# A change to a kernel

A Trainium2 kernel in raw Bass. Each change is traced through the code before it is run; then its result is given, and at the end why.

## The inputs

From the reference program:

~~~python
kernel_name = 'mk_adaln_d2_jaxref_r8_c28d15'
~~~

The reference program's inputs, by name, type and shape:

~~~text
L0_attn_x: float32 [16, 256, 128]
L0_attn_Wg: float32 [1, 128]
L0_attn_bg: float32 [1]
L0_attn_Wout: float32 [128, 128]
L0_attn_bout: float32 [128]
L0_ffn_m1: float32 [128, 64]
L0_ffn_m2: float32 [64, 8, 64]
L0_ffn_mb: float32 [8, 64]
L0_ffn_w1: float32 [128, 8, 64]
L0_ffn_w2: float32 [64, 8, 128]
L0_ffn_b2: float32 [128]
L0_c: float32 [16, 128]
L0_wmod: float32 [128, 768]
L1_attn_wq: float32 [1024, 128]
L1_attn_wk: float32 [1024, 128]
L1_attn_wv: float32 [1024, 128]
L1_attn_wo: float32 [128, 1024]
L1_ffn_U1: float32 [128, 32]
L1_ffn_V1: float32 [32, 512]
L1_ffn_b1: float32 [512]
L1_ffn_U2: float32 [512, 32]
L1_ffn_V2: float32 [32, 128]
L1_ffn_b2: float32 [128]
L1_c: float32 [16, 128]
L1_wmod: float32 [128, 768]
~~~

## The kernel

This version passes the check below. Parts that the changes do not touch are left out, as marked.

~~~python
from contextlib import ExitStack
import numpy as np
import concourse.bass as bass
from concourse import mybir
ALU = mybir.AluOpType
ACT = mybir.ActivationFunctionType
AX_X = mybir.AxisListType.X
F32 = mybir.dt.float32
F32R = mybir.dt.float32r
BF16 = mybir.dt.bfloat16
P = 128
B, T, D = 16, 256, 128
NT = T // P
TILES = B * NT
F = 512
FC = F // P
GROUPS, PICK = 8, 64
H, DH = 16, 64
HALF = DH // 2
PAIRS = H // 2
EPS = 1e-5
ROOT_STEPS = 12
ROWS = F + 3 * D
ROWS_SPLIT = 8
SWAP = [(i + 16) % 32 for i in range(32)]
TURN_AT = 2
V_AT = PAIRS - 4
WIDE = 4
class Signal:
    def __init__(self, ctx, nc, name, per_batch):
        self.sem = ctx.enter_context(nc.semaphore(name))
        self.per = per_batch
    def nth(self, t, n):
        return t * self.per + (self.per + n)
    def before(self, t, n):
        return t * self.per + n
def program(nc, a, out):
    ctx = ExitStack()
    with ctx:
        def sb(name, shape, dt=F32):
            return ctx.enter_context(nc.sbuf_tensor(name, shape, dt))
        def sem(name):
            return ctx.enter_context(nc.semaphore(name))
        signals = []
        def sig(name, per):
            signals.append(Signal(ctx, nc, name, per))
            return signals[-1]
        bank = [ctx.enter_context(nc.psum_tensor(f"bank{i}", [P, 512], F32)) for i in range(8)]
        x = sb("x", [P, TILES, D])
# ... lines 50 to 111 left out
        gate_hi, gate_lo, gate_a, gate_b = (
            r[0:B, i, :].rearrange("b (l k d) -> b l k d", l=2, k=2) for r in (rope_a, rope_b) for i in range(2))
        nmax = sb("nmax", [P, 4, NT])
        rsum = sb("rsum", [P, 4, NT])
        inv = sb("inv", [P, 4, NT])
        qk = gates0[:, 0:2048].rearrange("p (b a t) -> p b a t", b=4, a=2)
        oT = gates0[:, 2048:2560].rearrange("p (b t) -> p b t", b=2)
        probs = hid_flat[:, 0:1536].rearrange("p (b k) -> p b k", b=4)
        probsT = hid_flat[:, 1536:3072].rearrange("p (b k) -> p b k", b=4)
        s_x = sem("x_loaded")
        s_mod = sem("modulation_weights_loaded")
        s_const = sem("constants_loaded")
        s_rows = sem("bias_rows_spread")
        s_w = [sem(f"attention_weights_loaded_{i}") for i in range(2)]
        s_out = sem("output_stored")
        pre_v = sem("prologue_vector")
        pre_s = sem("prologue_scalar")
        pre_t = sem("prologue_tensor")
        x_stats = sem("input_statistics")
        w_split = sem("attention_weight_split")
        w_in_split = sem("feed_forward_weight_split")
        st_v = sem("rstd_vector_step")
        st_s = sem("rstd_root")
        def phase(tag, **counts):
            return {k: sig(f"{tag}_{k}", v) for k, v in counts.items()}
        L1 = phase("scan", xn=WIDE, xT=WIDE, h=WIDE, z=WIDE, g=WIDE, keep=WIDE, gh=WIDE, scanned=WIDE,
                   y=WIDE, gated=WIDE, x=WIDE, stats=WIDE)
        L2 = phase("pick", xn=1, xT=1, h=1, hi=1, lo=1, logits=2, top=2, hits=2, hitsT_ps=1, hitsT=1,
                   first=1, picked=2, hidden=1, hid=2, y=1, gated=1, x=1, stats=1)
        L3 = phase("attn", xn=1, xT=1, h=1, hi=1, lo=1, v_ps=4, v=4, qk_ps=PAIRS, swapped=PAIRS, mul=PAIRS,
                   mul2=PAIRS, rope=PAIRS, s=H, nmax=H, exp=H, inv=PAIRS, scaled=H, pT_ps=H, pT=H,
                   oT_ps=PAIRS, oT=PAIRS, y_add=PAIRS, gated=1, x=1, stats=1)
        L3["y"] = L3["y_add"]
        L4 = phase("gelu", xn=WIDE, xT=WIDE, h=WIDE, up=WIDE, act=WIDE * FC, y=WIDE, gated=WIDE, x=WIDE)
        MODS = [(cT, a["cT"]), (wmod, a["wmod"])]
        CONSTS = [
            (ident, a["ident"]), (wg, a["wg"]), (woutT, a["woutT"]), (rows, a["rows"]),
            (m1T, a["m1T"]), (m2, a["m2"]), (u1T, a["u1T"]), (v1, a["v1"]), (u2T, a["u2T"]), (v2, a["v2"]),
            (first, a["first"]), (causal, a["causal"]),
            (w2, a["w2"]), (b1, a["b1"]), (rope_tab, a["rope"]), (woT, a["woT"]),
        ]
        def full(tensor):
            return tensor[tuple(slice(None) for _ in tensor.shape)]
        block = ctx.enter_context(nc.Block())
        @block.sync
        def _(sp):
            for s in signals:
                sp.sem_inc(s.sem, s.per)
            for dst, src in MODS:
                sp.dma_start(full(dst), src).then_inc(s_mod, 16)
            for i in range(2):
# ... lines 163 to 176 left out
        N_CONST = 16 * (len(CONSTS) + 2)
        def row_tiles(t):
            return x[:, bass.ds(t * NT, NT), :]
        def ahead(t, n):
            return not isinstance(t, int) or t + n < B
        def started(t, n):
            return not isinstance(t, int) or t >= n
        def neighbours(t, p):
            return t + p // PAIRS, p % PAIRS
        @block.vector
        def _(dve):
            dve.memset(ones3[:, :], 1.0).then_inc(pre_v, 1)
            dve.memset(inv[:, :, :], 1.0).then_inc(pre_v, 1)
            dve.wait_ge(pre_s, 1)
            dve.tensor_tensor(silu[:, :, :], cT[:, :, :], silu_e[:, :, :], ALU.mult).then_inc(pre_v, 1)
            dve.wait_ge(s_const, N_CONST)
            for i in range(3):
# ... lines 194 to 199 left out
            for l in range(2):
                for k in range(4):
                    dve.tensor_scalar(modT[:, l, k, :], bank[0][:, (l * 4 + k) * B:(l * 4 + k + 1) * B],
                                      float(k % 2), None, ALU.add).then_inc(pre_v, 1)
            raw = bank[1][0:B, :].rearrange("b (l k d) -> b l k d", l=2, k=2)
            dve.tensor_copy(gate_row[:, :, :, :], raw).then_inc(pre_v, 1)
            dve.wait_ge(pre_v, 17)
            dve.tensor_scalar(gate_hi, gate_row[:, :, :, :], 0.25, None, ALU.max).then_inc(pre_v, 1)
            dve.tensor_scalar(gate_lo, gate_row[:, :, :, :], -0.25, None, ALU.min).then_inc(pre_v, 1)
            dve.wait_ge(pre_v, 19)
            def flat(t):
                return t.rearrange("b l k d -> b (l k d)")
            dve.scalar_tensor_tensor(out=flat(gate_a), in0=flat(gate_row[:, :, :, :]), scalar=0.0,
                                     in1=flat(gate_hi), op0=ALU.is_ge, op1=ALU.mult).then_inc(pre_v, 1)
            dve.scalar_tensor_tensor(out=flat(gate_b), in0=flat(gate_row[:, :, :, :]), scalar=0.0,
                                     in1=flat(gate_lo), op0=ALU.is_lt, op1=ALU.mult).then_inc(pre_v, 1)
            dve.wait_ge(pre_v, 21)
            dve.tensor_tensor(flat(gate_row[:, :, :, :]), flat(gate_a), flat(gate_b), ALU.add).then_inc(pre_v, 1)
# ... lines 218 to 221 left out
            def finish_rstd(n):
                done = [ROOT_STEPS * n]
                def then(ins, wait=True):
                    ins.then_inc(st_v, 1)
                    done[0] += 1
                    if wait:
                        dve.wait_ge(st_v, done[0])
                then(dve.tensor_tensor(apart[:, :], stats[:, :, 1], stats[:, :, 4], ALU.subtract), False)
                then(dve.tensor_tensor(mean[:, :], stats[:, :, 1], stats[:, :, 4], ALU.add), False)
                then(dve.tensor_tensor(var[:, :], stats[:, :, 2], stats[:, :, 5], ALU.add))
                then(dve.scalar_tensor_tensor(out=apart[:, :], in0=apart[:, :], scalar=0.25, in1=apart[:, :],
                                              op0=ALU.mult, op1=ALU.mult), False)
                then(dve.tensor_scalar(var[:, :], var[:, :], 1.0 / D, EPS, ALU.mult, ALU.add))
                then(dve.tensor_scalar(mean[:, :], mean[:, :], 0.5, None, ALU.mult), False)
                then(dve.tensor_tensor(var[:, :], var[:, :], apart[:, :], ALU.add))
                dve.wait_ge(st_s, n + 1)
                then(dve.reciprocal(rstd[:, :], root[:, :]))
                then(dve.tensor_tensor(newton[:, :], var[:, :], rstd[:, :], ALU.mult))
                then(dve.tensor_tensor(newton[:, :], newton[:, :], rstd[:, :], ALU.mult))
                then(dve.tensor_scalar(newton[:, :], newton[:, :], -0.5, 1.5, ALU.mult, ALU.add))
                then(dve.tensor_tensor(rstd[:, :], rstd[:, :], newton[:, :], ALU.mult))
                assert done[0] == ROOT_STEPS * (n + 1)
            def normalise(S, t, w, row, nth):
                dve.wait_ge(S["xT"].sem, S["xT"].before(t, nth))
                for j in range(NT):
                    i = row * NT + j
                    last = dve.tensor_scalar(
                        xn[:, w, j, :], x[:, bass.ds(i, 1), :].rearrange("p o d -> p (o d)"),
                        mean[:, bass.ds(i, 1)], rstd[:, bass.ds(i, 1)], ALU.subtract, ALU.mult)
                last.then_inc(S["xn"].sem, 1)
            def modulate(S, t, w, row, nth, psum, l, k):
                dve.wait_ge(S["xT"].sem, S["xT"].nth(t, nth))
                dve.tensor_scalar(hT[:, w, :], psum[:, 0:T], modT[:, l, 2 * k + 1, bass.ds(row, 1)],
                                  modT[:, l, 2 * k, bass.ds(row, 1)], ALU.mult, ALU.add).then_inc(S["h"].sem, 1)
            def add_gated(S, t, w, row, nth, psum, l, k, with_stats=True, y=None):
                dve.wait_ge(S["y"].sem, S["y"].nth(t, y or nth))
                gate_bc = gate[:, l, k, bass.ds(row, 1), :].to_broadcast([P, NT, D])
                dve.tensor_tensor(step[:, w, :, :], psum.rearrange("p (j d) -> p j d", j=NT), gate_bc, ALU.mult)\
                   .then_inc(S["gated"].sem, 1)
                dve.wait_ge(S["gated"].sem, S["gated"].nth(t, nth))
                dve.tensor_tensor(row_tiles(row), row_tiles(row), step[:, w, :, :], ALU.add).then_inc(S["x"].sem, 1)
                if not with_stats:
                    return
                dve.wait_ge(S["x"].sem, S["x"].nth(t, nth))
                for j in range(NT):
                    i = row * NT + j
                    last = dve.bn_stats(stats[:, bass.ds(i, 1), :].rearrange("p o s -> p (o s)"),
                                        x[:, bass.ds(i, 1), :].rearrange("p o d -> p (o d)"))
                last.then_inc(S["stats"].sem, 1)
            def scan_ahead(t):
                for w in range(WIDE):
                    normalise(L1, t, w, t * WIDE + w, w + 1)
                for w in range(WIDE):
                    dve.wait_ge(L1["z"].sem, L1["z"].before(t, w + 1))
                    modulate(L1, t, w, t * WIDE + w, w + 1, bank[2 * w + 1], 0, 0)
            def scan_group(t, more):
                for w in range(WIDE):
                    dve.wait_ge(L1["g"].sem, L1["g"].nth(t, w + 1))
                    dve.wait_ge(L1["scanned"].sem, L1["scanned"].before(t, w + 1))
                    dve.tensor_scalar(keep[:, w, :], g[:, w, :], -1.0, 1.0, ALU.mult, ALU.add)\
                       .then_inc(L1["keep"].sem, 1)
                    dve.tensor_tensor(gh[:, w, :], g[:, w, :], hT[:, w, :], ALU.mult).then_inc(L1["gh"].sem, 1)
                    dve.wait_ge(L1["keep"].sem, L1["keep"].nth(t, w + 1))
                    dve.wait_ge(L1["gh"].sem, L1["gh"].nth(t, w + 1))
                    dve.wait_ge(L1["y"].sem, L1["y"].before(t, w + 1))
                    dve.tensor_tensor_scan(scanned[:, w, :], keep[:, w, :], gh[:, w, :], 0.0,
                                           ALU.mult, ALU.add).then_inc(L1["scanned"].sem, 1)
                if more:
                    scan_ahead(t + 1)
                for w in range(WIDE):
                    add_gated(L1, t, w, t * WIDE + w, w + 1, bank[2 * w][:, 0:T], 0, 0)
            finish_rstd(0)
            dve.wait_ge(pre_v, 16)
# ... lines 295 to 299 left out
            def find_hits(t, j):
                groups = bank[1 + j][:, :].rearrange("p (g k) -> p g k", g=GROUPS)
                dve.wait_ge(L2["logits"].sem, L2["logits"].nth(t, j + 1))
                dve.wait_ge(L2["hitsT_ps"].sem, L2["hitsT_ps"].before(t, 1))
                dve.tensor_reduce(top[:, j, :], groups, AX_X, ALU.max).then_inc(L2["top"].sem, 1)
                dve.wait_ge(L2["top"].sem, L2["top"].nth(t, j + 1))
                dve.tensor_tensor(hits[:, j, :].rearrange("p (g k) -> p g k", g=GROUPS), groups,
                                  top[:, j, :].unsqueeze(2).to_broadcast([P, GROUPS, PICK]),
                                  ALU.is_ge).then_inc(L2["hits"].sem, 1)
            def pick_row(t, par):
                if ahead(t, 1):
                    for j in range(NT):
                        find_hits(t + 1, j)
                for c2 in range(2):
                    dve.wait_ge(L2["hidden"].sem, L2["hidden"].nth(t, 1))
                    dve.wait_ge(L2["picked"].sem, L2["picked"].nth(t, c2 + 1))
                    if started(t, 2):
                        dve.wait_ge(L2["y"].sem, L2["y"].before(t - 1, 1))
                    dve.scalar_tensor_tensor(
                        out=hid[:, par, 2 * c2:2 * c2 + 2, :].rearrange("p c t -> p (c t)"),
                        in0=bank[6 + c2][:, :], scalar=0.0,
                        in1=picked[:, 2 * c2:2 * c2 + 2, :].rearrange("p c t -> p (c t)"),
                        op0=ALU.max, op1=ALU.mult).then_inc(L2["hid"].sem, 1)
                if ahead(t, 3):
                    normalise(L2, t + 3, 1 - par, t + 3, 1)
                if started(t, 1):
                    add_gated(L2, t - 1, 1 - par, t - 1, 1, bank[0][:, 0:T], 0, 1)
            finish_rstd(1)
            for t in range(3):
                normalise(L2, t, t % 2, t, 1)
            for j in range(NT):
                find_hits(0, j)
            pick_row(0, 0)
            pick_row(1, 1)
            with dve.Fori(1, B // 2 - 2) as i:
                pick_row(2 * i, 0)
                pick_row(2 * i + 1, 1)
            for t in range(B - 4, B):
                pick_row(t, t % 2)
            add_gated(L2, B - 1, 1, B - 1, 1, bank[0][:, 0:T], 0, 1)
            dve.wait_ge(L2["stats"].sem, L2["stats"].nth(B - 1, 1))
            def rotate_swap(t, p):
                dve.wait_ge(L3["qk_ps"].sem, L3["qk_ps"].nth(t, p + 1))
                was = neighbours(t - 1, p + PAIRS - 2)
                dve.wait_ge(L3["rope"].sem, L3["rope"].nth(was[0], was[1] + 1))
                dve.stream_shuffle(rope_s[:, p % 2, :], bank[p % 2][:, :], SWAP).then_inc(L3["swapped"].sem, 1)
            def rotate_cos(t, p):
                dve.tensor_tensor(rope_a[:, p % 2, :], bank[p % 2][:, :],
                                  rope_tab[:, 0:2, :].rearrange("p a t -> p (a t)"), ALU.mult)\
                   .then_inc(L3["mul"].sem, 1)
            def row_max(t, h):
                s = bank[2 + h % 2]
                dve.wait_ge(L3["s"].sem, L3["s"].nth(t, h + 1))
                was = t - 1 + (h + H - 4) // H, (h + H - 4) % H
                dve.wait_ge(L3["exp"].sem, L3["exp"].nth(was[0], was[1] + 1))
                dve.tensor_reduce(nmax[:, h % 4, 0:1], s[:, 0:P], AX_X, ALU.max, negate=True)
                dve.tensor_reduce(nmax[:, h % 4, 1:2], s[:, P:3 * P], AX_X, ALU.max, negate=True)\
                   .then_inc(L3["nmax"].sem, 1)
            def divide(t, p):
                pair = slice(2 * p % 4, 2 * p % 4 + 2)
                dve.wait_ge(L3["exp"].sem, L3["exp"].nth(t, 2 * p + 2))
                dve.reciprocal(inv[:, pair, :], rsum[:, pair, :]).then_inc(L3["inv"].sem, 1)
                dve.wait_ge(L3["inv"].sem, L3["inv"].nth(t, p + 1))
                for h in (2 * p, 2 * p + 1):
                    b = h % 4
                    dve.tensor_scalar(probs[:, b, 0:P], probs[:, b, 0:P], inv[:, b, 0:1], None, ALU.mult)
                    dve.tensor_scalar(probs[:, b, P:3 * P], probs[:, b, P:3 * P], inv[:, b, 1:2], None, ALU.mult)\
                       .then_inc(L3["scaled"].sem, 1)
            def turn_tiles(t, behind):
                dve.wait_ge(L3["lo"].sem, L3["lo"].before(t, 1))
                dve.wait_ge(L3["xT"].sem, L3["xT"].nth(t, 1))
                if behind:
                    dve.wait_ge(L3["pT"].sem, L3["pT"].nth(t - 1, 2 * TURN_AT + 2))
                for j in range(NT):
                    last = dve.tensor_scalar(hT[:, 0, j * P:(j + 1) * P], bank[4 + j][:, 3 * P:4 * P],
                                             modT[:, 1, 1, bass.ds(t, 1)], modT[:, 1, 0, bass.ds(t, 1)],
                                             ALU.mult, ALU.add)
                last.then_inc(L3["h"].sem, 1)
            def attend_row(t, par, more, start=False):
                def later(n):
                    row, pair = neighbours(t, p + n)
                    return [(row, pair)] if (more if p + n >= PAIRS else not start) else []
                for p in range(PAIRS):
                    for row, pair in later(1):
                        row_max(row, 2 * pair)
                    for row, pair in later(2):
                        rotate_cos(row, pair)
                    if more and p == TURN_AT - 1:
                        normalise(L3, t + 1, 0, t + 1, 1)
                    for row, pair in later(1):
                        row_max(row, 2 * pair + 1)
                    for row, pair in later(3):
                        rotate_swap(row, pair)
                    for row, pair in later(1):
                        divide(row, pair)
                    if not start and p == 0 and started(t, 1):
                        add_gated(L3, t - 1, 0, t - 1, 1, bank[7][:, 0:T], 1, 0, y=PAIRS)
                    if more and p == TURN_AT:
                        turn_tiles(t + 1, not start)
            finish_rstd(2)
            attend_row(-1, 1, True, start=True)
            attend_row(0, 0, True)
            attend_row(1, 1, True)
            with dve.Fori(1, B // 2 - 1) as i:
                attend_row(2 * i, 0, True)
                attend_row(2 * i + 1, 1, True)
            attend_row(B - 2, 0, True)
            attend_row(B - 1, 1, False)
            add_gated(L3, B - 1, 0, B - 1, 1, bank[7][:, 0:T], 1, 0, y=PAIRS)
            dve.wait_ge(L3["stats"].sem, L3["stats"].nth(B - 1, 1))
            def gelu_ahead(t):
                for w in range(WIDE):
                    normalise(L4, t, w, t * WIDE + w, w + 1)
            def gelu_group(t, more):
                for w in range(WIDE):
                    dve.wait_ge(L4["up"].sem, L4["up"].before(t, w + 1))
                    modulate(L4, t, w, t * WIDE + w, w + 1, bank[4 + w], 1, 1)
                if more:
                    gelu_ahead(t + 1)
                for w in range(WIDE):
                    add_gated(L4, t, w, t * WIDE + w, w + 1, bank[4 + w][:, 0:T], 1, 1, with_stats=False)
            finish_rstd(3)
            gelu_ahead(0)
# ... lines 423 to 426 left out
        def _(act):
# ... lines 428 to 444 left out
            def roots(n):
                act.wait_ge(st_v, ROOT_STEPS * n + 7)
                act.activation(root[:, :], var[:, :], ACT.Sqrt).then_inc(st_s, 1)
# ... lines 448 to 454 left out
            def modulate_split(t, par):
                act.wait_ge(L2["xT"].sem, L2["xT"].nth(t, 1))
                act.wait_ge(L2["lo"].sem, L2["lo"].before(t, 1))
                act.wait_ge(L2["hidden"].sem, L2["hidden"].before(t - 1, 1))
                shift, scale = modT[:, 0, 2, bass.ds(t, 1)], modT[:, 0, 3, bass.ds(t, 1)]
                act.activation(hT[:, 0, :], bank[0][:, 0:T], ACT.Identity, bias=shift, scale=scale)\
                   .then_inc(L2["h"].sem, 1)
                act.activation(h_hi[:, par, :], bank[0][:, 0:T], ACT.Identity, bias=shift, scale=scale)\
                   .then_inc(L2["hi"].sem, 1)
            def pick_row(t, par):
                act.wait_ge(L2["hitsT_ps"].sem, L2["hitsT_ps"].nth(t, 1))
                act.wait_ge(L2["first"].sem, L2["first"].before(t, 1))
                act.activation(hitsT[:, :, :].rearrange("p c t -> p (c t)"), bank[3][:, :].bitcast(BF16), ACT.Copy)\
                   .then_inc(L2["hitsT"].sem, 1)
                if ahead(t, 2):
                    modulate_split(t + 2, par)
                act.wait_ge(L2["first"].sem, L2["first"].nth(t, 1))
                for c2 in range(2):
                    act.wait_ge(L2["hid"].sem, L2["hid"].before(t, c2 + 1))
                    act.activation(picked[:, 2 * c2:2 * c2 + 2, :].rearrange("p c t -> p (c t)"),
                                   bank[4 + c2][:, :], ACT.Relu).then_inc(L2["picked"].sem, 1)
# ... lines 476 to 486 left out
            def v_out(t, u, par):
                act.wait_ge(L3["v_ps"].sem, L3["v_ps"].nth(t, u + 1))
                act.activation(val[:, par, u // 2, (u % 2) * 512:(u % 2 + 1) * 512], bank[u % 2][:, :], ACT.Copy)\
                   .then_inc(L3["v"].sem, 1)
            def probs_out(t, h):
                act.wait_ge(L3["pT_ps"].sem, L3["pT_ps"].nth(t, h + 1))
                was = neighbours(t - 1, h // 2 + PAIRS - 2)
                act.wait_ge(L3["oT_ps"].sem, L3["oT_ps"].nth(was[0], was[1] + 1))
                act.activation(probsT[:, h % 4, :], bank[4 + h % 2][:, 0:3 * P], ACT.Copy)\
                   .then_inc(L3["pT"].sem, 1)
            def exps(t, h):
                s = bank[2 + h % 2]
                act.wait_ge(L3["nmax"].sem, L3["nmax"].nth(t, h + 1))
                was = t - 1 + (h + H - 4) // H, (h + H - 4) % H
                act.wait_ge(L3["pT_ps"].sem, L3["pT_ps"].nth(was[0], was[1] + 1))
                act.activation(probs[:, h % 4, 0:P], s[:, 0:P], ACT.Exp, bias=nmax[:, h % 4, 0:1],
                               accum_out=rsum[:, h % 4, 0:1])
                act.activation(probs[:, h % 4, P:3 * P], s[:, P:3 * P], ACT.Exp, bias=nmax[:, h % 4, 1:2],
                               accum_out=rsum[:, h % 4, 1:2]).then_inc(L3["exp"].sem, 1)
            def heads_out(t, p):
                act.wait_ge(L3["oT_ps"].sem, L3["oT_ps"].nth(t, p + 1))
                was = neighbours(t - 1, p + PAIRS - 2)
                act.wait_ge(L3["y_add"].sem, L3["y_add"].nth(was[0], was[1] + 1))
                act.activation(oT[:, p % 2, :], bank[6][:, 0:T], ACT.Copy).then_inc(L3["oT"].sem, 1)
            def round_h(t, par):
                act.wait_ge(L3["h"].sem, L3["h"].nth(t, 1))
                act.wait_ge(L3["qk_ps"].sem, L3["qk_ps"].before(t, 1))
                act.activation(h_hi[:, par, :], hT[:, 0, :], ACT.Copy).then_inc(L3["hi"].sem, 1)
            def attend_row(t, par, more, start=False):
                for p in range(PAIRS):
                    if not start:
                        if p >= 1:
                            heads_out(t, p - 1)
                        elif started(t, 1):
                            heads_out(t - 1, PAIRS - 1)
                    if more and p == TURN_AT + 1:
                        round_h(t + 1, 1 - par)
                    for side in range(2):
                        if not start:
                            probs_out(t, 2 * p + side)
                        if not start and p + 1 < PAIRS:
                            exps(t, 2 * p + 2 + side)
                        if more and p == PAIRS - 1:
                            exps(t + 1, side)
                    if more and p >= V_AT:
                        v_out(t + 1, p - V_AT, 1 - par)
            attend_row(-1, 1, True, start=True)
            attend_row(0, 0, True)
            attend_row(1, 1, True)
            with act.Fori(1, B // 2 - 1) as i:
                attend_row(2 * i, 0, True)
                attend_row(2 * i + 1, 1, True)
            attend_row(B - 2, 0, True)
            attend_row(B - 1, 1, False)
            heads_out(B - 1, PAIRS - 1)
            roots(3)
            with act.Fori(0, B // WIDE) as t:
                for w in range(WIDE):
                    act.wait_ge(L4["y"].sem, L4["y"].before(t, w + 1))
                    act.wait_ge(L4["up"].sem, L4["up"].nth(t, w + 1))
                    for c in range(FC):
                        act.activation(hid[:, w, c, :], bank[2 * (w % 2) + c // 2][:, (c % 2) * T:(c % 2 + 1) * T],
                                       ACT.Gelu_apprx_tanh, bias=b1[:, c:c + 1]).then_inc(L4["act"].sem, 1)
        @block.gpsimd
        def _(pool):
# ... lines 552 to 566 left out
            with pool.Fori(0, B // 2) as i:
                for par in range(2):
# ... lines 569 to 571 left out
                    pool.tensor_tensor(h_lo[:, par, :], hT[:, 0, :], h_hi[:, par, :].bitcast(F32), ALU.subtract)\
                        .then_inc(L2["lo"].sem, 1)
            def rope(t, p):
                pool.wait_ge(L3["swapped"].sem, L3["swapped"].nth(t, p + 1))
                pool.tensor_tensor(rope_b[:, p % 2, :], rope_s[:, p % 2, :],
                                   rope_tab[:, 2:4, :].rearrange("p a t -> p (a t)"), ALU.mult)\
                    .then_inc(L3["mul2"].sem, 1)
                pool.wait_ge(L3["mul2"].sem, L3["mul2"].nth(t, p + 1))
                pool.wait_ge(L3["mul"].sem, L3["mul"].nth(t, p + 1))
                was = neighbours(t - 1, p + PAIRS - 4)
                pool.wait_ge(L3["s"].sem, L3["s"].nth(was[0], 2 * was[1] + 2))
                pool.tensor_tensor(qk[:, p % 4, :, :].rearrange("p a t -> p (a t)"), rope_a[:, p % 2, :],
                                   rope_b[:, p % 2, :], ALU.add).then_inc(L3["rope"].sem, 1)
            def split_h(t, par):
                pool.wait_ge(L3["h"].sem, L3["h"].nth(t, 1))
                pool.wait_ge(L3["hi"].sem, L3["hi"].nth(t, 1))
                pool.tensor_tensor(h_lo[:, par, :], hT[:, 0, :], h_hi[:, par, :].bitcast(F32), ALU.subtract)\
                    .then_inc(L3["lo"].sem, 1)
            def attend_row(t, par, more, start=False):
                for p in range(PAIRS):
                    if more and p == TURN_AT + 1:
                        split_h(t + 1, 1 - par)
                    if not start and p + 3 < PAIRS:
                        rope(t, p + 3)
                    if more and p + 3 >= PAIRS:
                        rope(t + 1, p + 3 - PAIRS)
            attend_row(-1, 1, True, start=True)
            attend_row(0, 0, True)
# ... lines 600 to 606 left out
        def _(pe):
# ... lines 608 to 625 left out
            for n in range(B):
# ... lines 627 to 635 left out
                last.then_inc(pre_t, 1)
            def to_d_major(S, t, w, nth, psum):
                pe.wait_ge(S["xn"].sem, S["xn"].nth(t, nth))
                for j in range(NT):
                    last = pe.transpose(psum[:, j * P:(j + 1) * P], xn[:, w, j, :], ident[:, :])
                last.then_inc(S["xT"].sem, 1)
            def bias(psum, k):
                return pe.matmul(psum, ones3[:, :], rows3[:, F + k * D:F + (k + 1) * D], start=False, stop=True)
            def scan_ahead(t):
                for w in range(WIDE):
                    pe.wait_ge(L1["g"].sem, L1["g"].before(t, w + 1))
                    to_d_major(L1, t, w, w + 1, bank[2 * w + 1])
            def scan_group(t, more):
                for w in range(WIDE):
                    pe.wait_ge(L1["h"].sem, L1["h"].nth(t, w + 1))
                    pe.matmul(bank[2 * w + 1][:, 0:T], wg[:, 0:1].to_broadcast([P, P]), hT[:, w, :],
                              start=True, stop=True).then_inc(L1["z"].sem, 1)
                for w in range(WIDE):
# ... lines 654 to 659 left out
                    last.then_inc(L1["y"].sem, 1)
                if more:
                    scan_ahead(t + 1)
            pe.wait_ge(pre_s, 1 + 3 + B)
# ... lines 664 to 668 left out
            def find_logits(t, par):
                pe.wait_ge(L2["hi"].sem, L2["hi"].nth(t, 1))
                pe.wait_ge(L2["lo"].sem, L2["lo"].nth(t, 1))
                for j in range(NT):
                    tok = slice(j * P, (j + 1) * P)
                    ps = bank[1 + j][:, :]
                    pe.wait_ge(L2["hits"].sem, L2["hits"].before(t, j + 1))
                    pe.matmul(ps, h_hi[:, par, tok], w_in_hi[:, 0:F], start=True, stop=False)
                    pe.matmul(ps, h_hi[:, par, tok], w_in_lo[:, 0:F], start=False, stop=False)
                    pe.matmul(ps, h_lo[:, par, tok], w_in_hi[:, 0:F], start=False, stop=False)
                    pe.matmul(ps, ones3[:, :], rows3[:, 0:F], start=False, stop=True)\
                      .then_inc(L2["logits"].sem, 1)
            def find_hidden(t, par):
                pe.wait_ge(L2["hid"].sem, L2["hid"].before(t, 2))
                for c in range(FC):
                    f = slice(F + c * P, F + (c + 1) * P)
                    ps = bank[6 + c // 2][:, (c % 2) * T:(c % 2 + 1) * T]
                    pe.matmul(ps, w_in_hi[:, f], h_hi[:, par, :], start=True, stop=False)
                    pe.matmul(ps, w_in_hi[:, f], h_lo[:, par, :], start=False, stop=False)
                    last = pe.matmul(ps, w_in_lo[:, f], h_hi[:, par, :], start=False, stop=True)
                last.then_inc(L2["hidden"].sem, 1)
            def pick_row(t, par):
                hits_ps = bank[3][:, :].bitcast(BF16)
                pe.wait_ge(L2["hitsT"].sem, L2["hitsT"].before(t, 1))
                for j in range(NT):
                    pe.wait_ge(L2["hits"].sem, L2["hits"].nth(t, j + 1))
                    for c in range(FC):
                        last = pe.transpose(hits_ps[:, c * T + j * P:c * T + (j + 1) * P],
                                            hits[:, j, c * P:(c + 1) * P], ident_bf[:, :])
                last.then_inc(L2["hitsT_ps"].sem, 1)
                if started(t, 2):
                    pe.wait_ge(L2["gated"].sem, L2["gated"].before(t - 1, 1))
                if ahead(t, 2):
                    to_d_major(L2, t + 2, par, 1, bank[0])
                if ahead(t, 1):
                    find_logits(t + 1, 1 - par)
                pe.wait_ge(L2["hitsT"].sem, L2["hitsT"].nth(t, 1))
                pe.wait_ge(L2["picked"].sem, L2["picked"].before(t, 2))
                for c in range(FC):
                    last = pe.matmul(bank[4 + c // 2][:, (c % 2) * T:(c % 2 + 1) * T], first_bf[:, :],
                                     hitsT[:, c, :], start=True, stop=True)
                last.then_inc(L2["first"].sem, 1)
                if started(t, 1):
                    feed_out(t - 1, 1 - par, t + 2)
                if ahead(t, 1):
                    find_hidden(t + 1, 1 - par)
            def feed_out(t, par, turned):
                turned = turned if ahead(turned, 0) else B - 1
                pe.wait_ge(L2["hi"].sem, L2["hi"].nth(turned, 1))
                pe.wait_ge(L2["hid"].sem, L2["hid"].nth(t, 2))
                for j in range(NT):
                    ps = bank[0][:, j * P:(j + 1) * P]
                    for c in range(FC):
                        pe.matmul(ps, hid[:, par, c, j * P:(j + 1) * P], w2[:, c, :], start=(c == 0), stop=False)
                    last = bias(ps, 1)
                last.then_inc(L2["y"].sem, 1)
            to_d_major(L2, 0, 0, 1, bank[0])
            pe.wait_ge(L2["hi"].sem, L2["hi"].nth(0, 1))
            to_d_major(L2, 1, 1, 1, bank[0])
            pe.wait_ge(w_in_split, 5)
            pe.wait_ge(L2["hi"].sem, L2["hi"].nth(1, 1))
            find_logits(0, 0)
            find_hidden(0, 0)
            pick_row(0, 0)
            pick_row(1, 1)
            with pe.Fori(1, B // 2 - 2) as i:
                pick_row(2 * i, 0)
                pick_row(2 * i + 1, 1)
            for t in range(B - 4, B):
                pick_row(t, t % 2)
            pe.wait_ge(L2["gated"].sem, L2["gated"].nth(B - 2, 1))
            feed_out(B - 1, 1, B - 1)
            def project_v(t, u, par):
                tok = slice(u // 2 * P, (u // 2 + 1) * P)
                cols = slice((u % 2) * 512, (u % 2 + 1) * 512)
                if u == 0:
                    pe.wait_ge(L3["lo"].sem, L3["lo"].nth(t, 1))
                was = neighbours(t - 1, u + V_AT + 2)
                pe.wait_ge(L3["mul"].sem, L3["mul"].nth(was[0], was[1] + 1))
                ps = bank[u % 2][:, :]
                pe.matmul(ps, h_hi[:, par, tok], w_hi[:, 2, cols], start=True, stop=False)
                pe.matmul(ps, h_hi[:, par, tok], w_lo[:, 2, cols], start=False, stop=False)
                pe.matmul(ps, h_lo[:, par, tok], w_hi[:, 2, cols], start=False, stop=True)\
                  .then_inc(L3["v_ps"].sem, 1)
            def project(t, p, par):
                was = neighbours(t - 1, p + PAIRS - 2)
                pe.wait_ge(L3["mul"].sem, L3["mul"].nth(was[0], was[1] + 1))
                if p < 4:
                    pe.wait_ge(L3["v"].sem, L3["v"].nth(t, p + 1))
                cols = slice(p * P, (p + 1) * P)
                for i in range(2):
                    ps = bank[p % 2][:, i * T:(i + 1) * T]
                    pe.matmul(ps, w_hi[:, i, cols], h_hi[:, par, :], start=True, stop=False)
                    pe.matmul(ps, w_hi[:, i, cols], h_lo[:, par, :], start=False, stop=False)
                    last = pe.matmul(ps, w_lo[:, i, cols], h_hi[:, par, :], start=False, stop=True)
                last.then_inc(L3["qk_ps"].sem, 1)
            def scores(t, h):
                p, side = h // 2, slice((h % 2) * DH, (h % 2 + 1) * DH)
                pe.wait_ge(L3["rope"].sem, L3["rope"].nth(t, p + 1))
                was = t - 1 + (h + H - 2) // H, (h + H - 2) % H
                pe.wait_ge(L3["exp"].sem, L3["exp"].nth(was[0], was[1] + 1))
                s = bank[2 + h % 2]
                q, k = qk[side, p % 4, 0, :], qk[side, p % 4, 1, :]
                pe.matmul(s[:, 0:P], q[:, 0:P], k[:, 0:P], start=True, stop=False)
                pe.matmul(s[:, 0:P], ident_bf[:, :], causal_bf[:, :], start=False, stop=True)
                pe.matmul(s[:, P:3 * P], q[:, P:T], k[:, :], start=True, stop=False)
                pe.matmul(s[:, 2 * P:3 * P], ident_bf[:, :], causal_bf[:, :], start=False, stop=True)\
                  .then_inc(L3["s"].sem, 1)
            def transpose_probs(t, h):
                pe.wait_ge(L3["scaled"].sem, L3["scaled"].nth(t, h + 1))
                was = t - 1 + (h + H - 2) // H, (h + H - 2) % H
                pe.wait_ge(L3["pT"].sem, L3["pT"].nth(was[0], was[1] + 1))
                for blk in range(3):
                    cols = slice(blk * P, (blk + 1) * P)
                    last = pe.transpose(bank[4 + h % 2][:, cols], probs[:, h % 4, cols], ident[:, :])
                last.then_inc(L3["pT_ps"].sem, 1)
            def transpose_tiles(t):
                pe.wait_ge(L3["xn"].sem, L3["xn"].nth(t, 1))
                for j in range(NT):
                    last = pe.transpose(bank[4 + j][:, 3 * P:4 * P], xn[:, 0, j, :], ident[:, :])
                last.then_inc(L3["xT"].sem, 1)
            def weigh(t, p, par):
                if p == 0:
                    pe.wait_ge(L3["v"].sem, L3["v"].nth(t, 4))
                was = neighbours(t - 1, p + PAIRS - 1)
                pe.wait_ge(L3["oT"].sem, L3["oT"].nth(was[0], was[1] + 1))
                pe.wait_ge(L3["pT"].sem, L3["pT"].nth(t, 2 * p + 2))
                for kt in range(NT):
                    for h in (2 * p, 2 * p + 1):
                        side = slice((h % 2) * DH, (h % 2 + 1) * DH)
                        last = pe.matmul(bank[6][side, kt * P:T], val[:, par, kt, h * DH:(h + 1) * DH],
                                         probsT[:, h % 4, 2 * kt * P:(2 + kt) * P], start=(kt == 0), stop=(kt == 1),
                                         skip_group_check=True)
                last.then_inc(L3["oT_ps"].sem, 1)
            def project_out(t, p):
                pe.wait_ge(L3["oT"].sem, L3["oT"].nth(t, p + 1))
                if p == 0:
                    pe.wait_ge(L3["gated"].sem, L3["gated"].before(t, 1))
                for j in range(NT):
                    last = pe.matmul(bank[7][:, j * P:(j + 1) * P], oT[:, p % 2, j * P:(j + 1) * P], woT[:, p, :],
                                     start=(p == 0 and j == 0), stop=(p == PAIRS - 1), skip_group_check=True)
                last.then_inc(L3["y_add"].sem, 1)
            def attend_row(t, par, more, start=False):
                for p in range(PAIRS):
                    if more and p == TURN_AT + 1 and not start:
                        pe.wait_ge(L3["h"].sem, L3["h"].nth(t + 1, 1))
                    for side in range(2):
                        if not start and p + 1 < PAIRS:
                            scores(t, 2 * p + 2 + side)
                        if more and p == PAIRS - 1:
                            scores(t + 1, side)
                        if more and p == TURN_AT and side == 0:
                            transpose_tiles(t + 1)
                        if not start:
                            transpose_probs(t, 2 * p + side)
                    if not start and p + 3 < PAIRS:
                        project(t, p + 3, par)
                    if more and p + 3 >= PAIRS:
                        project(t + 1, p + 3 - PAIRS, 1 - par)
                    if more and p >= V_AT:
                        project_v(t + 1, p - V_AT, 1 - par)
                    if not start:
                        if p >= 1:
                            project_out(t, p - 1)
                        elif started(t, 1):
                            project_out(t - 1, PAIRS - 1)
                        weigh(t, p, par)
            pe.wait_ge(w_split, 6)
            attend_row(-1, 1, True, start=True)
            attend_row(0, 0, True)
            attend_row(1, 1, True)
            with pe.Fori(1, B // 2 - 1) as i:
                attend_row(2 * i, 0, True)
                attend_row(2 * i + 1, 1, True)
# ... lines 843 to 845 left out
            def gelu_ahead(t):
                for w in range(WIDE):
                    pe.wait_ge(L4["gated"].sem, L4["gated"].before(t, w + 1))
                    to_d_major(L4, t, w, w + 1, bank[4 + w])
            def up(t, w):
                pe.wait_ge(L4["h"].sem, L4["h"].nth(t, w + 1))
                if w >= 2:
                    pe.wait_ge(L4["act"].sem, L4["act"].nth(t, FC * (w - 1)))
                else:
                    pe.wait_ge(L4["act"].sem, L4["act"].before(t, FC * (w + 3)))
                for c in range(FC):
                    last = pe.matmul(bank[2 * (w % 2) + c // 2][:, (c % 2) * T:(c % 2 + 1) * T],
                                     uv1[:, c * P:(c + 1) * P], hT[:, w, :], start=True, stop=True)
                last.then_inc(L4["up"].sem, 1)
            def down(t, w):
                pe.wait_ge(L4["act"].sem, L4["act"].nth(t, FC * (w + 1)))
                for j in range(NT):
                    ps = bank[4 + w][:, j * P:(j + 1) * P]
                    for c in range(FC):
                        pe.matmul(ps, hid[:, w, c, j * P:(j + 1) * P], uv2[:, c, :], start=(c == 0), stop=False)
                    last = bias(ps, 2)
                last.then_inc(L4["y"].sem, 1)
# ... lines 868 to 875 left out
def constants():
    inv_freq = (1.0 / np.float32(10000.0) ** (np.arange(0, DH, 2, dtype=np.float32) / np.float32(DH))).astype(np.float32)
    angle = np.outer(np.arange(T, dtype=np.float32), inv_freq).astype(np.float32)
    cos, sin = np.cos(angle).T, np.sin(angle).T
    lo, hi = slice(0, HALF // 2), slice(HALF // 2, HALF)
    cos4 = np.concatenate([cos[lo], cos[lo], cos[hi], cos[hi]] * 2)
    sin4 = np.concatenate([-sin[lo], sin[lo], -sin[hi], sin[hi]] * 2)
    scale = np.float32(DH ** -0.5)
    rope = np.stack([cos4 * scale, cos4, sin4 * scale, sin4], axis=1).astype(np.float32)
    i = np.arange(P)
    causal = np.where(i[None, :] > i[:, None], np.float32(-1e30), np.float32(0))
    same = (i[:, None] // PICK == i[None, :] // PICK) & (i[:, None] < i[None, :])
    first = np.eye(P, dtype=np.float32) - 2 * same.astype(np.float32)
    return {"ident": np.eye(P, dtype=np.float32), "causal": causal.astype(np.float32), "first": first, "rope": rope}
def kernel(**inputs):
    import numpy as _np
# ... lines 892 to 895 left out
    def paired(w):
        return w.reshape(H, 2, 2, HALF // 2, D).transpose(0, 2, 1, 3, 4).reshape(H * DH, D)
    wq, wk, wv = i["L1_attn_wq"], i["L1_attn_wk"], i["L1_attn_wv"]
    arrays = {
# ... lines 900 to 904 left out
        "woutT": i["L0_attn_Wout"].T,
        "rows": _np.concatenate([i["L0_ffn_mb"].reshape(F), i["L0_attn_bout"], i["L0_ffn_b2"], i["L1_ffn_b2"]])[None],
        "m1T": i["L0_ffn_m1"].T,
        "m2": i["L0_ffn_m2"].reshape(DH, F),
# ... lines 909 to 921 left out
    args = {k[3:-5]: nc.dram_tensor(k, v.shape, _mybir.dt.from_np(v.dtype), kind="ExternalInput").ap()
            for k, v in arrays.items()}
    out = nc.dram_tensor("out_0_dram", (P, TILES, D), F32, kind="ExternalOutput").ap()
    program(nc, args, out)
    r = _run(nc, [arrays], core_ids=[0])
    got = r.results[0]["out_0_dram"]
    return _np.ascontiguousarray(_np.asarray(got).transpose(1, 0, 2).reshape(B, T, D))
~~~

## The check

Each version is built for the chip and then run in the instruction-level simulator with its race detector on. The run must end, and the outputs must be finite and agree with the reference within bounds. A version can fail by a data race, a semaphore race, a deadlock, NaN or inf, wrong values, a read of memory that it has not written, or a refusal by the build. The simulator fills memory that was never written with NaN and refuses most reads of bytes that still belong to an earlier tile.

## Change 1, to the kernel above

~~~diff
--- before.py
+++ after.py
@@ -253,21 +253,26 @@
                 dve.wait_ge(S["xT"].sem, S["xT"].nth(t, nth))
                 dve.tensor_scalar(hT[:, w, :], psum[:, 0:T], modT[:, l, 2 * k + 1, bass.ds(row, 1)],
                                   modT[:, l, 2 * k, bass.ds(row, 1)], ALU.mult, ALU.add).then_inc(S["h"].sem, 1)
-            def add_gated(S, t, w, row, nth, psum, l, k, with_stats=True, y=None):
+            def apply_gate(S, t, w, row, nth, psum, l, k, y=None):
                 dve.wait_ge(S["y"].sem, S["y"].nth(t, y or nth))
                 gate_bc = gate[:, l, k, bass.ds(row, 1), :].to_broadcast([P, NT, D])
                 dve.tensor_tensor(step[:, w, :, :], psum.rearrange("p (j d) -> p j d", j=NT), gate_bc, ALU.mult)\
                    .then_inc(S["gated"].sem, 1)
+            def add_step(S, t, w, row, nth):
                 dve.wait_ge(S["gated"].sem, S["gated"].nth(t, nth))
                 dve.tensor_tensor(row_tiles(row), row_tiles(row), step[:, w, :, :], ALU.add).then_inc(S["x"].sem, 1)
-                if not with_stats:
-                    return
+            def new_stats(S, t, row, nth):
                 dve.wait_ge(S["x"].sem, S["x"].nth(t, nth))
                 for j in range(NT):
                     i = row * NT + j
                     last = dve.bn_stats(stats[:, bass.ds(i, 1), :].rearrange("p o s -> p (o s)"),
                                         x[:, bass.ds(i, 1), :].rearrange("p o d -> p (o d)"))
                 last.then_inc(S["stats"].sem, 1)
+            def add_gated(S, t, w, row, nth, psum, l, k, with_stats=True, y=None):
+                apply_gate(S, t, w, row, nth, psum, l, k, y)
+                add_step(S, t, w, row, nth)
+                if with_stats:
+                    new_stats(S, t, row, nth)
             def scan_ahead(t):
                 for w in range(WIDE):
                     normalise(L1, t, w, t * WIDE + w, w + 1)
@@ -338,10 +343,11 @@
                 pick_row(t, t % 2)
             add_gated(L2, B - 1, 1, B - 1, 1, bank[0][:, 0:T], 0, 1)
             dve.wait_ge(L2["stats"].sem, L2["stats"].nth(B - 1, 1))
-            def rotate_swap(t, p):
+            def rotate_ready(t, p):
                 dve.wait_ge(L3["qk_ps"].sem, L3["qk_ps"].nth(t, p + 1))
                 was = neighbours(t - 1, p + PAIRS - 2)
                 dve.wait_ge(L3["rope"].sem, L3["rope"].nth(was[0], was[1] + 1))
+            def rotate_swap(t, p):
                 dve.stream_shuffle(rope_s[:, p % 2, :], bank[p % 2][:, :], SWAP).then_inc(L3["swapped"].sem, 1)
             def rotate_cos(t, p):
                 dve.tensor_tensor(rope_a[:, p % 2, :], bank[p % 2][:, :],
@@ -355,10 +361,14 @@
                 dve.tensor_reduce(nmax[:, h % 4, 0:1], s[:, 0:P], AX_X, ALU.max, negate=True)
                 dve.tensor_reduce(nmax[:, h % 4, 1:2], s[:, P:3 * P], AX_X, ALU.max, negate=True)\
                    .then_inc(L3["nmax"].sem, 1)
-            def divide(t, p):
+            def divide(t, p, swap):
                 pair = slice(2 * p % 4, 2 * p % 4 + 2)
+                for row, other in swap:
+                    rotate_ready(row, other)
                 dve.wait_ge(L3["exp"].sem, L3["exp"].nth(t, 2 * p + 2))
                 dve.reciprocal(inv[:, pair, :], rsum[:, pair, :]).then_inc(L3["inv"].sem, 1)
+                for row, other in swap:
+                    rotate_swap(row, other)
                 dve.wait_ge(L3["inv"].sem, L3["inv"].nth(t, p + 1))
                 for h in (2 * p, 2 * p + 1):
                     b = h % 4
@@ -382,18 +392,27 @@
                 for p in range(PAIRS):
                     for row, pair in later(1):
                         row_max(row, 2 * pair)
-                    for row, pair in later(2):
-                        rotate_cos(row, pair)
+                    if not start:
+                        for row, pair in later(2):
+                            rotate_cos(row, pair)
                     if more and p == TURN_AT - 1:
                         normalise(L3, t + 1, 0, t + 1, 1)
                     for row, pair in later(1):
                         row_max(row, 2 * pair + 1)
-                    for row, pair in later(3):
-                        rotate_swap(row, pair)
                     for row, pair in later(1):
-                        divide(row, pair)
-                    if not start and p == 0 and started(t, 1):
-                        add_gated(L3, t - 1, 0, t - 1, 1, bank[7][:, 0:T], 1, 0, y=PAIRS)
+                        divide(row, pair, later(3))
+                    if start and p < PAIRS - 1:
+                        for row, pair in later(3):
+                            rotate_ready(row, pair)
+                            rotate_cos(row, pair)
+                            rotate_swap(row, pair)
+                    if not start and started(t, 1):
+                        if p == 0:
+                            apply_gate(L3, t - 1, 0, t - 1, 1, bank[7][:, 0:T], 1, 0, y=PAIRS)
+                        if p == 1:
+                            add_step(L3, t - 1, 0, t - 1, 1)
+                        if p == 3:
+                            new_stats(L3, t - 1, t - 1, 1)
                     if more and p == TURN_AT:
                         turn_tiles(t + 1, not start)
             finish_rstd(2)
@@ -519,8 +538,6 @@
                             heads_out(t, p - 1)
                         elif started(t, 1):
                             heads_out(t - 1, PAIRS - 1)
-                    if more and p == TURN_AT + 1:
-                        round_h(t + 1, 1 - par)
                     for side in range(2):
                         if not start:
                             probs_out(t, 2 * p + side)
@@ -528,6 +545,8 @@
                             exps(t, 2 * p + 2 + side)
                         if more and p == PAIRS - 1:
                             exps(t + 1, side)
+                        if more and p == TURN_AT + 1 and side == 0:
+                            round_h(t + 1, 1 - par)
                     if more and p >= V_AT:
                         v_out(t + 1, p - V_AT, 1 - par)
             attend_row(-1, 1, True, start=True)
@@ -810,8 +829,6 @@
                 last.then_inc(L3["y_add"].sem, 1)
             def attend_row(t, par, more, start=False):
                 for p in range(PAIRS):
-                    if more and p == TURN_AT + 1 and not start:
-                        pe.wait_ge(L3["h"].sem, L3["h"].nth(t + 1, 1))
                     for side in range(2):
                         if not start and p + 1 < PAIRS:
                             scores(t, 2 * p + 2 + side)
@@ -819,6 +836,8 @@
                             scores(t + 1, side)
                         if more and p == TURN_AT and side == 0:
                             transpose_tiles(t + 1)
+                        if more and p == TURN_AT + 1 and side == 0 and not start:
+                            pe.wait_ge(L3["h"].sem, L3["h"].nth(t + 1, 1))
                         if not start:
                             transpose_probs(t, 2 * p + side)
                     if not start and p + 3 < PAIRS:
~~~

### Trace

1. The hunks, in order.
 - `add_gated` splits into `apply_gate`, `add_step` and `new_stats` (`step`, `x`, `stats`; semaphores `gated`, `x`, `stats`).
 - `rotate_swap` loses its two waits to `rotate_ready` (`qk_ps`, `rope`).
 - `divide` takes a `swap` list. It runs `rotate_ready` before the exp wait and `rotate_swap` between the reciprocal and the `inv` wait.
 - In DVE `attend_row`, `rotate_cos` by `later(2)` is skipped in the start row. A start branch for p < 7 runs ready, cos, swap. The gated add is spread over p = 0, 1, 3.
 - In ACT, `round_h` moves after `exps` of side 0.
 - In PE, the `h` wait moves after the first scores of p = 3.

2. Split of the gated add. For row t, `apply_gate` of t-1 runs at p=0, `add_step` at p=1 after `gated.nth`, and `new_stats` at p=3 after `x.nth`. Could `step[:, 0]` be overwritten too early? The next `apply_gate` is at p=0 of row t+1, after the p=3 wait on `x`, so the read is complete. `normalise` at p=1 touches row t+1 of x while `add_step` touches t-1: disjoint. Row 0 is skipped by `started(0, 1)`. Row 15 handles 14, and the unchanged `add_gated(B - 1)` handles 15. Counts stay at one per row. The bank 7 guard `gated.before(t, 1)` on PE is still fed at p=0.

3. Instance counts of cos and swap. With PAIRS = 8 and start=True, `later(3)` is pair 0 at p=5, pair 1 at p=6 and pair 2 at p=7. The start branch covers p=5 and p=6: cos 0, swap 0, cos 1, swap 1. At p=7, `divide(0, 0, [(0,2)])` gives swap 2. Row 0, p=0 then gives cos 2 from `later(2)`. In a middle row at p=3, divide takes pair 4 and swap pair 6, and cos 6 comes at p=4. In row 15, `later(3)` is empty from p=5, while `later(1)` lasts to p=6. No increment is lost or doubled.

4. Does the later swap in `divide` make a cycle? At start p=7, `rotate_ready(0, 2)` needs `qk_ps` 3 and rope of pair 0. PE gives the first in `project(0, 2)`, which needs cos 0 and v 3; Pool gives the second from swap 0 and cos 0. Both were issued at p=5. The exp wait needs scores(0, 1), which needs only rope 0. In a middle row at p=3, exp 10 needs rope of pair 4, whose swap was issued at p=1. No edge leads back to the held swap.

5. ACT and PE moves at p=3. `round_h` now follows `probs_out(t, 6)` and `exps(t, 8)`. The first needs a transpose behind PE's `h` wait. `h` comes from `turn_tiles`, which needs pT 6, already issued by ACT at p=2. `exps(t, 8)` needs nmax 9 from DVE after `turn_tiles`, and scores(t, 8), which needs rope of pair 4, issued by Pool at p=1, before `split_h`. So `hi` arrives and Pool proceeds. On PE, scores(t, 8) writes bank 2 only. The transposes into banks 4 and 5 still come after the `h` wait, so the columns 3P:4P read is closed off. In the start row `round_h` simply follows an empty side.

6. WAR on `rope_a` and `rope_s`. `rotate_ready(t, p)` waits for rope of p-2 and stands before both writers. In the middle rows the swap has the wait in front of it inside `divide`, and cos follows one trip later. Operands are as before: bank or SBUF inputs, SBUF output. Nothing is wrong here.

7. Who frees banks 0 and 1? Readers of `bank[p % 2]` are swap and cos. PE waits only for `L3["mul"]`, in both `project` and `project_v`; it never waits for `swapped`. That suffices while cos is the later reader: DVE is a strict FIFO, so mul's increment follows the swap. In middle rows swap 6 at p=3 still precedes cos 6 at p=4. Pair 2 has its swap in start p=7 and its cos in row 0, p=0. These close.

8. The start branch has the opposite order: `rotate_cos(row, pair)` increments mul, then `rotate_swap(row, pair)` reads the bank. Does another wait cover swap 0? PE at start:
 - p=5: `project(0, 0)` writes bank 0, then `project_v(0, 1)` writes bank 1.
 - p=6: `project(0, 1)` writes bank 1 after v reaches its second copy. Then `project_v(0, 2)` does `was = neighbours(-1, 2 + 4 + 2)` = (0, 0), waits `mul.nth(0, 1)`, and writes `bank[0]` with start=True.

 The mul increment is cos 0's completion, and `rotate_swap(0, 0)` comes after it on DVE, still reading all 512 columns of bank 0. So the wait can pass with the swap unfinished.

9. Is there an indirect order from swap 0 to that write? The other waits PE met by p=6 are `lo`, `v` 1 and 2, and mul values already preset. `v` comes from ACT copies that depend on `v_ps` alone. The first PE wait that depends on a swap is `rope.nth(0, 1)` in scores(0, 0), at p=7, after `project_v(0, 2)`. So no order exists. Pair 1 repeats it: swap 1 reads bank 1, and `project_v(0, 3)` at p=7 waits `mul.nth(0, 2)`, the cos 1 increment. The rope 0 wait there says nothing of swap 1.

10. Consequence. The Trainium skill's PSUM page says that TensorE writing and VectorE accessing the same bank and quadrant at once is a collision, not arbitrated by the hardware, and that guards must be by semaphore. Here the guard names the earlier of two readers. By time the PE may well come later, since it must finish `project(0, 1)` first, but no semaphore enforces that.

11. Weighing. The gate split, the divide interleave and the `h` and `hi` moves close on named waits. The reversed pair in the start branch leaves `rotate_swap(0, 0)` unordered with `project_v(0, 2)` on bank 0, and likewise for bank 1. This absence of an edge holds on every schedule, and no hang precedes it. Wrong values would need the write to come before the swap is done, and rank below. The forecast is a data race on PSUM bank 0 in the start row.

Verdict before the run: it fails with a data race (chance of passing: 7 in 100).

### Result

The version failed with a data race.

~~~text
PsumBankConflict: PSUM bank conflict (core 0): PE WRITE(bank0) and the earlier DVE READ(bank0) both use PSUM bank 0, partitions 0-31, and nothing orders them: the earlier instruction is DVE instruction #448 and engine PE is only synchronized with DVE instructions through #447.
Prior Instruction I-1184 : DVE StreamShuffle out=[dt.float32@stage_set+1024:[[2048, 128], [1, 512]]] in=[dt.float32@bank0_set:[[512, 128], [1, 512]]] mask=(16, 17, 18, 19, 20, 21, 22, 23, 24, 25, 26, 27, 28, 29, 30, 31, 0, 1, 2, 3, 4, 5, 6, 7, 8, 9, 10, 11, 12, 13, 14, 15)  update:S[attn_swapped]++1
Current Instruction I-5418 :  PE Matmult wait:S[attn_mul]>=9 out=[dt.float32@bank0_set:[[512, 128], [1, 512]]] in=[dt.float32r@w_hi_set+2048:[[3072, 128], [1, 512]], dt.float32r@h_hi_set+128:[[512, 128], [1, 128]]] start_tensor_calc=True stop_tensor_calc=False tile_size=(128, 128) tile_position=(0, 0) 
~~~

## Trying a fix

Steps 8 and 9 found it. `attn_mul>=9` is `mul.nth(0, 1)` in `project_v(0, 2)`; DVE #447 is `rotate_cos(0, 0)`, and the unordered #448 is `rotate_swap(0, 0)`. The `mul` increment must come from bank 0's last reader; reordering the start branch also cures bank 1.

~~~diff
--- before.py
+++ after.py
@@ -405,6 +405,6 @@
                         for row, pair in later(3):
                             rotate_ready(row, pair)
+                            rotate_swap(row, pair)
                             rotate_cos(row, pair)
-                            rotate_swap(row, pair)
                     if not start and started(t, 1):
                         if p == 0:
~~~

With swap before cos, the existing `mul` wait orders PE after both readers for pairs 0 and 1; pair 2 already has that order. `rotate_ready` still precedes both writes, and neither operation waits on the other, so no new cycle appears. The counts of `swapped` and `mul` stay the same. The remaining risk is a second fault in the split gate or the moved `h` wait and `round_h`, which the early stop hid; their waits close on recount. Chance of passing: 93 in 100.

The patched version passed the check.

The pass confirms that the patched version, one swapped pair of lines, is clean under the race detector; it was not run on a chip. The patch cures the fault and adds no wait. It gives up only the change's cos-first order in the start branch, so `mul` now waits behind the shuffle there. "The `mul` increment must come from bank 0's last reader" is too strong: a PE wait for `swapped` would also order the write.

## Why change 1 failed

The deciding rule is from the Trainium skill's PSUM page: guard a bank × quadrant by semaphore, since TensorE writing while VectorE reads is a collision the chip does not arbitrate. In the passing kernel the swap of a pair came one trip before its cos, so on the FIFO DVE queue mul also covered the swap. A chip whose timing overlaps them would be harmed (not run); a write that lands first also destroys what the swap must read.

The trace in hindsight. The forecast was right, by the real cause. Step 8 decided it, with step 9 excluding an indirect order. Two steps are false in detail. Step 7 says that the readers of `bank[p % 2]` are swap and cos and that PE waits only for mul: ACT's `v_out` also reads banks 0 and 1, `project` also waits for `v` when p < 4, and `project_v` waits for `lo` when u is 0. None of these orders swap 0 before `project_v(0, 2)`, so the doubt about `swapped` stands. The other is step 9, "The other waits PE met by p=6 are `lo`, `v` 1 and 2, and mul values already preset". PE also waited for `w_split` and, in `transpose_tiles(0)`, for `xn`. Neither depends on swap 0, so its conclusion holds. The bank 1 pair, swap 1 against `project_v(0, 3)` behind mul 10, is not in the message; the patched version puts swap 1 before cos 1 as well. It keeps the split gate and the moved `h` wait and `round_h`, so its pass agrees with steps 2 and 5, though no run tested those hunks alone.

To carry over. When a change swaps two readers of one PSUM bank or SBUF buffer on one engine, find which reader's semaphore the next writer waits for. Check in every branch, the start-up branch included, that it is still the later reader's, or that another wait orders the writer after the later reader.
